# A change to a kernel

A Trainium2 kernel in raw Bass. Each change is traced through the code before it is run; then its result is given, and at the end why.

## The inputs

The reference program's inputs, by name, type and shape:

~~~text
x: float32 [2500, 256]
src: int32 [80000]
dst: int32 [80000]
L0_gnn_W_l: float32 [256, 256]
L0_gnn_W_r: float32 [256, 256]
L0_gnn_b_r: float32 [256]
L0_mix_Wq: float32 [256, 256]
L0_mix_bq: float32 [256]
L0_mix_Wk: float32 [256, 256]
L0_mix_bk: float32 [256]
L0_mix_Wv: float32 [256, 256]
L0_mix_bv: float32 [256]
L0_mix_Wo: float32 [256, 256]
L0_mix_bo: float32 [256]
L0_mix_W1: float32 [256, 1024]
L0_mix_b1: float32 [1024]
L0_mix_W2: float32 [1024, 256]
L0_mix_b2: float32 [256]
L0_mix_ln1_g: float32 [256]
L0_mix_ln1_b: float32 [256]
L0_mix_ln2_g: float32 [256]
L0_mix_ln2_b: float32 [256]
L0_ffn_attention_mask: float32 [8, 1, 1, 512]
L0_ffn_wr: float32 [256, 1]
L0_ffn_br: float32 [1]
L0_ffn_w1: float32 [256, 1024]
L0_ffn_b1: float32 [1024]
L0_ffn_w2: float32 [1024, 256]
L0_ffn_b2: float32 [256]
~~~

## The kernel

This version passes the check below. Parts that the changes do not touch are left out, as marked.

~~~python
import concourse.bass as bass
from concourse import mybir
from contextlib import ExitStack
P = 128
N = 2500
D = 256
DK = D // P
H = 1024
HK = H // P
HEADS = 8
DH = D // HEADS
HPC = P // DH
E = 80000
NT = -(-N // P)
LAST = N - (NT - 1) * P
ET = E // P
W = 4
WPB = P // W
NW = NT * WPB
WG = 5
GW = NW // WG
TPW = 2
RUN = TPW * P
ER = 64
KEYS = W * NT
WPU = 4
UPB = WPB // WPU
TPU = WPU * TPW
TPH = TPU // 2
OH = 4
EP = 125
EK = E // ER // EP
EPS = 1e-5
LO = 2.0 ** 11
KEEP = int(0.5 * N) - 1
NS = -(-KEEP // (2 * P))
SLOTS = 2 * P * NS
ROWS = ["bk", "bv", "bo", "g1", "c1", "b2", "g2", "c2", "bg", "wr", "fb2"]
CW = P + HPC
class Tile:
    def __init__(self, n, j=None):
        self.n, self.j, self.par = n, j, n % 2
        self.i = n if j is None else j * 2 + n
        self.half = n // 2 if j is None else j + n // 2
    def back(self, k):
        return Tile(self.n - k, self.j)
    def real(self):
        return self.j is not None or 0 <= self.n < NT
    def done(self, per=1):
        if self.j is None:
            return per * max(0, min(self.n + 1, NT))
        return self.i * per + per
def steps(eng, total, body):
    for n in range(5):
        body(Tile(n))
    with eng.Fori(0, 7) as j:
        body(Tile(5, j))
        body(Tile(6, j))
    for n in range(19, total):
        body(Tile(n))
def wait(eng, sem, value):
    if not isinstance(value, int) or value > 0:
        eng.wait_ge(sem, value)
def wait_apart(eng, sem, value, met):
    if not isinstance(value, int):
        value = eng.snap(eng.to_reg(value))
    eng.wait_ge(*met)
    eng.wait_ge(sem, value)
class Chain:
    def __init__(self, eng, sem, per, tile=0):
        self.eng, self.sem, self.per, self.base, self.n = eng, sem, per, tile * per, 0
    def __call__(self, ins, met=None):
        self.n += 1
        assert self.n <= self.per
        ins.then_inc(self.sem, 1)
        if met:
            wait_apart(self.eng, self.sem, self.base + self.n, met)
        else:
            self.eng.wait_ge(self.sem, self.base + self.n)
def gps_layer(nc, x, src, dst, w_l, w_r, w_q, w_k, w_v, w_o, w_1, w_2, f_1, f_2, rows, cols, out,
              xq_d, xg_d, w_d, xb_d):
    f32, f16, i32 = mybir.dt.float32, mybir.dt.float16, mybir.dt.int32
    ALU, ACT = mybir.AluOpType, mybir.ActivationFunctionType
    V, G, A, T = nc.vector, nc.gpsimd, nc.scalar, nc.tensor
    NR = len(ROWS)
    ctx = ExitStack()
    with ctx:
        def sb(name, shape, dt=f32):
            return ctx.enter_context(nc.sbuf_tensor(name, shape, dt))
        def over(held, at, shape, dt=f32):
            size, n = {f32: 4, i32: 4, f16: 2}[dt], 1
            for k in shape[1:]:
                n *= k
            end = at + -(-n * size // 4)
            v = held[0:shape[0], at:end].bitcast(dt)[:, 0:n] if dt != f32 else held[0:shape[0], at:end]
            if len(shape) == 3:
                v = v.rearrange("p (a b) -> p a b", a=shape[1])
            if len(shape) == 4:
                v = v.rearrange("p (a b c) -> p a b c", a=shape[1], b=shape[2])
            return v, end
        def sem(name):
            return ctx.enter_context(nc.semaphore(name))
# ... lines 103 to 108 left out
        wo = sb("wo", [P, DK, D])
        wl = sb("wl", [P, DK, D])
        wrr = sb("wrr", [P, DK, D])
        w1 = sb("w1", [P, DK, H])
        w2 = sb("w2", [P, HK, D])
        f1 = sb("f1", [P, DK, H])
        f2 = sb("f2", [P, HK, D])
# ... lines 116 to 120 left out
        later = sb("later", [P, P])
        iota = sb("iota", [P, P, TPH], f16)
# ... lines 123 to 131 left out
        adj_m = sb("adj", [P, NT * P])
        adj = adj_m[:, :].bitcast(f16).rearrange("p (u c d) -> p u c d", u=2, c=NT)
        dlast, at = over(adj_m, 0, [EP, EK, ER], i32)
        e_d, at = over(adj_m, at, [GW, WG, RUN], i32)
        passed, at = over(e_m, 0, [EP, EK, NW], f16)
        e_a, at = over(e_m, 0, [GW, WG, RUN], i32)
        e_b, at = over(e_m, at, [GW, WG, RUN], i32)
        e_c, at = over(e_m, at, [GW, WG, RUN], i32)
# ... lines 140 to 149 left out
        oh_s, at = over(oh_m, 0, [P, OH, 2, P * TPH], f16)
        oh_k, at = over(oh_m, at, [P, OH, 2, KEYS * TPH], f16)
# ... lines 152 to 162 left out
        xs, at = over(hid_m, 0, [P, 2, D])
        lo32, at = over(hid_m, at, [P, D])
        xt_s, at = over(hid_m, at, [P, 2, D])
        qp_s, at = over(hid_m, at, [P, 2, D])
        kb, at = over(oh_m, 0, [P, D])
        kmin, at = over(oh_m, at, [P, D])
        kexp, at = over(oh_m, at, [P, D])
        qb, at = over(oh_m, at, [P, D])
        qmin, at = over(oh_m, at, [P, D])
        qexp, at = over(oh_m, at, [P, D])
        kphi, at = over(oh_m, at, [P, 2, D])
        vv, at = over(oh_m, at, [P, 2, DK, P + 1])
        io_m = sb("io", [P, 6 * D])
        wkv, at = over(io_m, 0, [P, DK, 2 * D])
        wq, at = over(io_m, at, [P, DK, D])
        ksum = sb("ksum", [P, DK])
        kvm = sb("kvm", [P, DK, CW])
        qs, at = over(io_m, 0, [P, 2, D])
        xts, at = over(io_m, at, [P, 2, D])
        xin, at = over(io_m, at, [P, 2, D])
# ... lines 183 to 193 left out
        ht, at = over(hid_m, 0, [P, HK, P])
# ... lines 195 to 205 left out
        wall = sb("wall", [P, NT])
        xn16_m = xn16[:, :, :].rearrange("p c f -> p (c f)").bitcast(f32)
        wrow, at = over(xn16_m, 0, [P, N])
        beats, at = over(xn16_m, at, [P, 2, NT * P], f16)
        scrap, _ = over(e_m, 0, [P, 2, N], f16)
        tok = sb("tok", [P, NT, 2], f16)
        places, at = over(adj_m, 0, [P, SLOTS], f16)
        oh_r, at = over(adj_m, at, [P, 2, SLOTS], f16)
        ahead = sb("ahead", [P, NT])
        n_later = sb("n_later", [P, NT])
        rank = sb("rank", [P, NT])
        stok = sb("stok", [P, 2 * NS, 2])
        sid = sb("sid", [P, 2 * NS], i32)
        gx2, _ = over(acc_m, 0, [P, 2 * NS, 2 * D])
        x2t, at = over(e_m, 0, [P, DK, 2 * P])
        gt, at = over(e_m, at, [P, 2, HK * 2 * P])
        gt = gt.rearrange("p u (m t) -> p u m t", m=HK)
        yo, at = over(hid_m, 0, [P, 2, D])
        ws = sb("ws", [P, 2, 2])
        wt = sb("wt", [NT, P])
        bank = [ctx.enter_context(nc.psum_tensor(f"bank{i}", [P, 512], f32)) for i in range(8)]
        pT, pKV, pQ, pAcc = bank[0:2], bank[2:4], bank[4:6], bank[6:8]
        pW, pG, pX, pN, pH, pY = bank[0:2], bank[2], bank[3], bank[4], bank[5:7], bank[7]
        pS, pK = (bank[0], bank[1], bank[6]), (bank[2], bank[3], bank[7])
        pF, pR = bank[0:2] + bank[5:7], (bank[7], bank[2])
        names = """const rows_in cols_in wkv_in wq_in w_in dst_in pad vset eset epass cnt idx gat
            var rstd ln xs_ready xn_ready x16 x16c xT xTc KV kvb kc kmin kexp kphi Q qb qmin qexp
            qphi acc kvm cov flag etr ecol tot blkc oh win Aev agg num att atc aggr aggn T1 T1c OG
            og ogc ve1 r1 x1c x1p x1 gxb T2 T2c W1 rel W2 y1 ln2c ve2 r2 z1 x2c x2 ve3 r3 ln3c
            xn2 wsum w base wt wtc wd wrow tail beats beaten rank ohr sids sidc wsc ybj ranked picked T3 T3c F1 gel F2 yoc yo
            sx ssrc sdst sg soh smm sc sacc""".split()
        s = {n: sem("s_" + n) for n in names}
        s_x = [sem(f"s_xload{i}") for i in range(4)]
        s_st = [sem(f"s_xtstore{i}") for i in range(2)]
        s_sq = [sem(f"s_qstore{i}") for i in range(2)]
        s_q = [sem(f"s_qload{i}") for i in range(2)]
# ... lines 242 to 247 left out
        CH = NT // 4
        x_t = x[0:(NT - 1) * P, :].rearrange("(c p) f -> p c f", p=P)
        dst_r = dst.rearrange("(t e) -> t e", e=ER)
        src_r = src.rearrange("(t e) -> t e", e=ER)
        src_c = src.rearrange("(n a) -> n a", a=1)
        dst_c = dst.rearrange("(n a) -> n a", a=1)
        NCONST = 27
        VSET = 15
        block = ctx.enter_context(nc.Block())
        @block.sync
        def _(sp):
            sp.dma_start(dlast[:, :, :], dst.rearrange("(p k e) -> p k e", p=EP, e=ER)).then_inc(s["dst_in"], 16)
            for i in range(4):
                n = min(CH * (i + 1), NT - 1)
                sp.dma_start(xn[:, CH * i:n, :], x_t[:, CH * i:n, :]).then_inc(s_x[i], 16)
            sp.wait_ge(s["pad"], 1)
            sp.dma_start(xn[0:LAST, NT - 1, :], x[N - LAST:N, :]).then_inc(s_x[3], 16)
            for w_sb, w_in in ((wo, w_o), (wl, w_l), (wrr, w_r), (w1, w_1), (w2, w_2), (f1, f_1), (f2, f_2)):
                sp.dma_start(w_sb[:, :, :], w_in.rearrange("(k p) n -> p k n", p=P)).then_inc(s["w_in"], 16)
            def store(st):
                t = st.back(1)
                if t.real():
                    sp.wait_ge(s["xTc"], t.done())
                    sp.dma_start(xq_d[t.i, :, 0:D], xt_s[:, t.par, :]).then_inc(s_st[t.par], 16)
                t = st.back(3)
                if t.real():
                    sp.wait_ge(s["qphi"], t.done())
                    sp.dma_start(xq_d[t.i, :, D:2 * D], qp_s[:, t.par, :]).then_inc(s_sq[t.par], 16)
            steps(sp, NT + 3, store)
            for u in range(2):
                sp.wait_ge(s_st[u], 16 * NT // 2)
                sp.wait_ge(s_sq[u], 16 * NT // 2)
            sp.wait_ge(s["flag"], 1)
            fast = sp.value_load(flag[0:1, 0:1], min_val=0, max_val=1)
            with sp.If(fast == 0):
# ... lines 283 to 288 left out
            def load_store(st):
                t = st.back(-1)
                def q_of(t):
                    if t.real():
                        wait(sp, s["num"], t.back(2).done())
                        sp.dma_start(qs[:, t.par, :], xq_d[t.i, :, D:2 * D]).then_inc(s_q[t.par], 16)
                if st.j is None and st.n == 0:
# ... lines 296 to 307 left out
                if t3.real():
                    pair = (xb[:, t3.par, :], xb[:, t3.par, D:2 * D])
                    wait_apart(sp, s["base"], t3.done(), (s["flag"], 1))
                    sp.dma_start(xb_d[bass.ds(t3.i * P, P), :], pair[0]).then_inc(s_bs[t3.par], 16)
                    if t3.j is None and t3.n == NT - 1:
# ... lines 313 to 315 left out
            steps(sp, NT + 3, load_store)
            sp.wait_ge(s["wtc"], 1)
            sp.dma_start(w_d.rearrange("(c p) -> c p", p=P), wt[:, :]).then_inc(s["wd"], 16)
            sp.wait_ge(s["wd"], 16)
            sp.wait_ge(s["agg"], NT)
            sp.dma_start(wrow, w_d[0:N].partition_broadcast(P)).then_inc(s["wrow"], 16)
            sp.wait_ge(s["w_in"], 16 * 7)
            for u in range(2):
                sp.wait_ge(s_bs[u], 16 * NT // 2)
                sp.wait_ge(s_os[u], 16 * NT // 2)
                sp.wait_ge(s_sc[u], 16 * NS)
        @block.gpsimd
        def _(pool):
            link = Chain(pool, s["const"], NCONST)
            G.iota(win0[:, :], pattern=[[W, NW]], base=0, channel_multiplier=0,
                   allow_small_or_imprecise_dtypes=True).then_inc(s["eset"], 1)
            G.iota(key0[:, :], pattern=[[-KEYS * GW, WG]], base=0, channel_multiplier=-KEYS,
                   allow_small_or_imprecise_dtypes=True).then_inc(s["eset"], 1)
            G.memset(one16[:, :], 1.0).then_inc(s["eset"], 1)
            link(G.memset(minus_half[:, :], -0.5))
# ... lines 336 to 359 left out
                        allow_small_or_imprecise_dtypes=True))
            link(G.iota(tok[:, :, 1], pattern=[[1, NT]], base=0, channel_multiplier=0,
                        allow_small_or_imprecise_dtypes=True))
            link(G.iota(n_later[:, :], pattern=[[-P, NT]], base=N - 1, channel_multiplier=-1,
                        allow_small_or_imprecise_dtypes=True))
            link(G.memset(ahead[:, :], 0.0))
            for h in range(HPC):
                r = slice(h * DH, (h + 1) * DH)
                link(G.memset(same_head[r, r], 1.0))
                link(G.memset(head_of[r, h:h + 1], 1.0))
            link(G.memset(acc[:, :, :], 0.0))
            link(G.memset(dacc[:, :], 0.0))
            pool.wait_ge(s["rows_in"], 16)
            link(G.tensor_tensor(cgb[:, :], row["bg"], row["c2"], ALU.add))
            assert link.n == link.per
            with pool.Fori(0, NT) as t:
# ... lines 376 to 381 left out
                c16(G.tensor_tensor(lo32[:, :], xt, hi, ALU.subtract), met=(s["var"], 1))
                G.tensor_tensor(lo, lo32[:, :], scale_lo[:, :].broadcast_to([P, D]), ALU.mult).then_inc(s["x16"], 1)
            pool.wait_ge(s["flag"], 1)
            fast = pool.value_load(flag[0:1, 0:1], min_val=0, max_val=1)
# ... lines 386 to 391 left out
            def norm_tail(st):
                t1, t2, t3 = st.back(1), st.back(2), st.back(3)
                if t3.real():
                    pool.wait_ge(s["ve3"], t3.done())
                    G.tensor_tensor(rs[:, 2:3], ves[:, 2:3], minus_half[:, 0:1], ALU.pow).then_inc(s["r3"], 1)
                    wait_apart(pool, s["xn2"], t3.done(), (s["flag"], 1))
                    G.tensor_tensor(xb[:, t3.par, D:2 * D], x2[:, :], xb[:, t3.par, 0:D], ALU.add).then_inc(s["base"], 1)
                if t1.real():
                    pool.wait_ge(s["ve1"], t1.done())
# ... lines 401 to 404 left out
                    pool.wait_ge(s["x1c"], t1.done())
                    G.tensor_tensor(x1a[:, :], x1a[:, :], row["g1"], ALU.mult).then_inc(s["x1p"], 1)
                    pool.wait_ge(s["x1p"], t1.done())
                    wait(pool, s["T2"], t1.back(2).done())
                    wait(pool, s["ve2"], t1.back(2).done())
                    G.tensor_tensor(x1[:, t1.par, :], x1a[:, :], row["c1"], ALU.add).then_inc(s["x1"], 1)
                if t2.real():
                    pool.wait_ge(s["ve2"], t2.done())
                    G.tensor_tensor(rs[:, 1:2], ves[:, 1:2], minus_half[:, 0:1], ALU.pow).then_inc(s["r2"], 1)
                    pool.wait_ge(s["z1"], t2.done())
                    G.tensor_tensor(z1[:, :], z1[:, :], row["g2"], ALU.mult).then_inc(s["x2c"], 1)
                    pool.wait_ge(s["x2c"], t2.done())
                    wait(pool, s["w"], t2.back(1).done())
                    wait(pool, s["base"], t2.back(1).done())
                    G.tensor_tensor(x2[:, :], z1[:, :], gxb[:, t2.par, :], ALU.add).then_inc(s["x2"], 1)
            pool.wait_ge(s["const"], NCONST)
            steps(pool, NT + 3, norm_tail)
            pool.wait_ge(s["agg"], NT)
            pool.wait_ge(s["num"], NT)
            G.iota(places[:, :], pattern=[[1, SLOTS]], base=0, channel_multiplier=0,
                   allow_small_or_imprecise_dtypes=True).then_inc(s["tail"], 1)
            pool.wait_ge(s["sids"], 1)
            pool.wait_ge(s["aggr"], NT)
            for u in range(2):
                pool.wait_ge(s_bs[u], 16 * NT // 2)
            for c in range(2 * NS):
                G.indirect_dma_start(gx2[:, c, :], None, xb_d[:, :],
                                     bass.IndirectOffsetOnAxis(ap=sid[:, c:c + 1], axis=0)).then_inc(s_gx[c // 2], 16)
            for u in range(2):
                pool.wait_ge(s_os[u], 16 * NT // 2)
            for c in range(2 * NS):
                r = min(P, KEEP - c * P)
                pool.wait_ge(s["yo"], c + 1)
                G.indirect_dma_start(out[:, :], bass.IndirectOffsetOnAxis(ap=sid[0:r, c:c + 1], axis=0),
                                     yo[0:r, c % 2, :], None).then_inc(s_sc[c % 2], 16)
        @block.scalar
        def _(act):
# ... lines 442 to 447 left out
            def qkv(st):
                t = st.back(1)
                if t.real():
                    act.wait_ge(s["xT"], t.done())
                    wait(act, s["Q"], t.back(2).done())
                    if t.j is not None or t.n >= 2:
                        act.wait_ge(s_st[t.par], t.half * 16)
                    A.activation(xt_s[:, t.par, :], pT[t.par][:, 0:D], ACT.Copy).then_inc(s["xTc"], 1)
                t = st.back(2)
                if t.real():
                    act.wait_ge(s["Q"], t.done())
                    wait(act, s["qphi"], t.back(1).done())
                    for m in range(DK):
                        i = A.activation(qb[:, m * P:(m + 1) * P], pQ[t.par][:, m * P:(m + 1) * P], ACT.Identity,
                                         bias=bq[:, m:m + 1])
                    i.then_inc(s["qb"], 1)
                    act.wait_ge(s["kmin"], t.done())
                    wait(act, s["kphi"], t.back(1).done())
                    A.activation(kexp[:, :], kmin[:, :], ACT.Exp).then_inc(s["kexp"], 1)
                    act.wait_ge(s["qmin"], t.done())
                    A.activation(qexp[:, :], qmin[:, :], ACT.Exp).then_inc(s["qexp"], 1)
            steps(act, NT + 2, qkv)
            def adj_out(a, w):
                act.wait_ge(s["win"], a.i * UPB + w + 1)
                if w == 0:
                    wait(act, s["num"], a.back(2).done())
                A.activation(adj[:, a.par, :, w * WPU * W:(w + 1) * WPU * W],
                             pW[w % 2][:, 0:WPU * KEYS].rearrange("p (d c) -> p c d", c=NT), ACT.Copy).then_inc(s["Aev"], 1)
# ... lines 476 to 484 left out
                def relu(half):
                    act.wait_ge(s["W1"], t2.i * 2 + half + 1)
                    for m in range(half * HK // 2, (half + 1) * HK // 2):
                        i = A.activation(ht[:, m, :], pH[half][:, (m % 4) * P:(m % 4 + 1) * P], ACT.Relu,
                                         bias=b1c[:, m:m + 1])
                    i.then_inc(s["rel"], 1)
# ... lines 491 to 499 left out
                if a.real():
                    adj_out(a, 2)
                if a.real():
                    for w in range(3, UPB):
                        adj_out(a, w)
            steps(act, NT + 2, mix)
            for c in range(NT):
                r = min(P, N - c * P)
                act.wait_ge(s["beats"], c + 1)
                wait(act, s["beaten"], c - 1)
                A.activation(scrap[0:r, c % 2, 0:N - c * P],
                             beats[0:r, c % 2, c * P:N], ACT.Copy, accum_out=ahead[0:r, c:c + 1]).then_inc(s["beaten"], 1)
            for q in range(NS):
                act.wait_ge(s["T3"], q + 1)
                A.activation(x2t[:, :, :].rearrange("p k q -> p (k q)"), pX[:, :], ACT.Copy).then_inc(s["T3c"], 1)
                for m in range(HK):
                    if m % 2 == 0:
                        act.wait_ge(s["F1"], q * HK // 2 + m // 2 + 1)
                    if m == 0:
                        wait(act, s["F2"], (q - 1) * 2)
                    i = A.activation(gt[:, q % 2, m, :], pF[m // 2][:, m % 2 * 2 * P:(m % 2 + 1) * 2 * P],
                                     ACT.Gelu_apprx_tanh, bias=fb1c[:, m:m + 1])
                    if m % 2 == 1:
                        i.then_inc(s["gel"], 1)
        @block.vector
        def _(dve):
# ... lines 526 to 533 left out
            for q in range(4):
# ... lines 535 to 544 left out
                if q == 0:
                    dve.wait_ge(s["cnt"], 1)
                    V.tensor_scalar(gidx[:, :], pT[0][0:GW, 0:WG], float((E - RUN) // ER), None,
                                    ALU.min).then_inc(s["idx"], 1)
            dve.wait_ge(s["rstd"], 1)
            e_f = [e[:, :, :].bitcast(f32) for e in (e_a, e_b, e_c, e_d)]
            def sources():
                dve.wait_ge(s["gat"], 16 * 2 * WG)
                link(V.tensor_scalar(e_c[:, :, :], e_a[:, :, :], 7, None, ALU.logical_shift_right))
                link(V.tensor_scalar(e_d[:, :, :], e_a[:, :, :], P - 1, None, ALU.bitwise_and))
            def edge_keys():
                link(V.tensor_copy(e_f[0], e_d[:, :, :]))
                for g in range(WG):
                    i = V.tensor_scalar(e_f[3][:, g, :], e_b[:, g, :], float(NT), key0[:, g:g + 1], ALU.mult, ALU.add)
                link(i)
            def count_found():
                link(V.tensor_tensor(e_f[3], e_f[3], e_c[:, :, :], ALU.add))
                link(V.tensor_scalar(e_f[1], e_f[3], 0.0, None, ALU.is_ge))
                V.scalar_tensor_tensor(out=e_f[2].rearrange("p a b -> p (a b)"),
                                       in0=e_f[3].rearrange("p a b -> p (a b)"), scalar=float(KEYS),
                                       in1=e_f[1].rearrange("p a b -> p (a b)"),
                                       op0=ALU.is_lt, op1=ALU.mult, accum_out=cov[:, :]).then_inc(s["cov"], 1)
            edge_work = {4: sources, NT: edge_keys, NT + 1: count_found}
            def qkv(st):
                if st.real():
                    t = st
                    xt = xn[:, bass.ds(t.i, 1), :].rearrange("p a f -> p (a f)")
                    m = mv[:, bass.ds(t.i, 1), 0:1].rearrange("p a f -> p (a f)")
                    r = rstd[:, bass.ds(t.i, 1)]
                    wait(dve, s["xT"], t.back(2).done())
                    V.tensor_scalar(xs[:, t.par, :], xt, m, r, ALU.subtract, ALU.mult).then_inc(s["xs_ready"], 1)
                    V.tensor_scalar(xt, xt, m, r, ALU.subtract, ALU.mult).then_inc(s["xn_ready"], 1)
                    if t.j is None and t.n == 0:
                        dve.wait_ge(s["rows_in"], 16)
                    if t.j is None and t.n == 2:
                        dve.wait_ge(s["rstd"], 2)
                t = st.back(3)
                if t.real():
                    dve.wait_ge(s["kexp"], t.done())
                    wait(dve, s["acc"], t.back(2).done())
                    V.scalar_tensor_tensor(out=kphi[:, t.par, :], in0=kb[:, :], scalar=0.0, in1=kexp[:, :],
                                           op0=ALU.max, op1=ALU.add).then_inc(s["kphi"], 1)
                    dve.wait_ge(s["qexp"], t.done())
                    if t.j is not None or t.n >= 2:
                        dve.wait_ge(s_sq[t.par], t.half * 16)
                    V.scalar_tensor_tensor(out=qp_s[:, t.par, :], in0=qb[:, :], scalar=0.0, in1=qexp[:, :],
                                           op0=ALU.max, op1=ALU.add).then_inc(s["qphi"], 1)
                t = st.back(2)
                if t.real():
                    dve.wait_ge(s["KV"], t.done())
                    wait(dve, s["kphi"], t.back(1).done())
                    V.tensor_tensor(kb[:, :], pKV[t.par][:, 0:D], row["bk"], ALU.add).then_inc(s["kc"], 1)
                    wait(dve, s["acc"], t.back(2).done())
                    V.tensor_tensor(vv[:, t.par, :, 0:P], pKV[t.par][:, D:2 * D].rearrange("p (k f) -> p k f", k=DK),
                                    row["bv"].rearrange("p (k f) -> p k f", k=DK), ALU.add).then_inc(s["kvb"], 1)
                    dve.wait_ge(s["kc"], t.done())
                    wait(dve, s["kexp"], t.back(1).done())
                    V.tensor_scalar(kmin[:, :], kb[:, :], 0.0, None, ALU.min).then_inc(s["kmin"], 1)
                    dve.wait_ge(s["qb"], t.done())
                    wait(dve, s["qexp"], t.back(1).done())
                    V.tensor_scalar(qmin[:, :], qb[:, :], 0.0, None, ALU.min).then_inc(s["qmin"], 1)
                if st.j is None and st.n in edge_work:
                    edge_work[st.n]()
# ... lines 608 to 691 left out
            def statistics(lk, n, r, out_sem):
                lk(V.bn_stats(bn[:, n, :], r), met=(s["kvm"], 1))
                lk(V.bn_aggr(mvs[:, n, :], bn[:, n, :]))
                V.tensor_scalar(ves[:, n:n + 1], mvs[:, n, 1:2], EPS, None, ALU.add).then_inc(out_sem, 1)
            def after_attention(t):
                lk = Chain(dve, s["ogc"], 4, t.i)
                dve.wait_ge(s["OG"], t.done())
                V.tensor_tensor(r1[:, :], pN[:, 0:D], row["bo"], ALU.add).then_inc(s["ogc"], 1)
                dve.wait_ge(s_xi[t.par], (t.half + 1) * 16)
                wait(dve, s["gxb"], t.back(1).done())
                V.tensor_tensor(gx[:, :], pN[:, D:2 * D], xin[:, t.par, :], ALU.add).then_inc(s["og"], 1)
                lk.n = 1
                dve.wait_ge(s["ogc"], lk.base + 1)
                lk(V.tensor_tensor(r1[:, :], r1[:, :], xn[:, bass.ds(t.i, 1), :].rearrange("p a f -> p (a f)"), ALU.add))
                statistics(lk, 0, r1[:, :], s["ve1"])
            def norm1(t):
                dve.wait_ge(s["r1"], t.done())
                wait(dve, s["x1"], t.back(1).done())
                V.tensor_scalar(x1a[:, :], r1[:, :], mvs[:, 0, 0:1], rs[:, 0:1], ALU.subtract, ALU.mult).then_inc(s["x1c"], 1)
            def after_ff(t):
                lk = Chain(dve, s["ln2c"], 3, t.i)
                dve.wait_ge(s["W2"], t.done())
                V.tensor_tensor(r2[:, :], pY[:, 0:D], row["b2"], ALU.add).then_inc(s["y1"], 1)
                dve.wait_ge(s["y1"], t.done())
                dve.wait_ge(s["x1"], t.done())
                lk(V.tensor_tensor(r2[:, :], r2[:, :], x1[:, t.par, :], ALU.add))
                lk(V.bn_stats(bn[:, 1, :], r2[:, :]), met=(s["kvm"], 1))
                lk(V.bn_aggr(mvs[:, 1, :], bn[:, 1, :]))
                V.tensor_scalar(ves[:, 1:2], mvs[:, 1, 1:2], EPS, None, ALU.add).then_inc(s["ve2"], 1)
            def norm2(t):
                dve.wait_ge(s["r2"], t.done())
                wait(dve, s["x2"], t.back(1).done())
                V.tensor_scalar(z1[:, :], r2[:, :], mvs[:, 1, 0:1], rs[:, 1:2], ALU.subtract, ALU.mult).then_inc(s["z1"], 1)
            def stats3(t):
                lk = Chain(dve, s["ln3c"], 2, t.i)
                dve.wait_ge(s["x2"], t.done())
                statistics(lk, 2, x2[:, :], s["ve3"])
            def norm3(t):
                dve.wait_ge(s["r3"], t.done())
                wait(dve, s["base"], t.back(2).done())
                if t.j is not None or t.n >= 2:
                    dve.wait_ge(s_bs[t.par], t.half * 16)
                    dve.wait_ge(s_os[t.par], t.half * 16)
                V.tensor_scalar(xb[:, t.par, 0:D], x2[:, :], mvs[:, 2, 0:1], rs[:, 2:3], ALU.subtract, ALU.mult).then_inc(s["xn2"], 1)
                dve.wait_ge(s["xn2"], t.done())
                V.tensor_tensor_reduce(out=yb[:, :], in0=xb[:, t.par, 0:D], in1=row["wr"], scale=1.0, scalar=0.0,
                                       op0=ALU.mult, op1=ALU.add, accum_out=wraw[:, :]).then_inc(s["wsum"], 1)
                dve.wait_ge(s["wsum"], t.done())
                V.tensor_tensor(wall[:, bass.ds(t.i, 1)], wraw[:, :], br, ALU.add).then_inc(s["w"], 1)
# ... lines 741 to 771 left out
            steps(dve, NT + 3, mix)
            dve.wait_ge(s["wt"], 1)
            V.tensor_copy(wt[:, :], pX[0:NT, 0:P]).then_inc(s["wtc"], 1)
            dve.wait_ge(s["agg"], NT)
            V.memset(beats[:, :, N:NT * P], 0.0)
            dve.wait_ge(s["wrow"], 16)
            for c in range(NT):
                r = min(P, N - c * P)
                lo, hi = c * P, c * P + r
                wait(dve, s["beaten"], c - 1)
                wait(dve, s["ranked"], c - 1)
                me = wall[0:r, c:c + 1]
                i = V.scalar_tensor_tensor(out=beats[0:r, c % 2, lo:hi], in0=wrow[0:r, lo:hi], scalar=me,
                                           in1=later[0:r, 0:r], op0=ALU.is_le, op1=ALU.mult)
                if hi < N:
                    i = V.tensor_scalar(beats[0:r, c % 2, hi:N], wrow[0:r, hi:N], me, None, ALU.is_le)
                i.then_inc(s["beats"], 1)
            rl = Chain(dve, s["rank"], 2)
            dve.wait_ge(s["beaten"], NT)
            rl(V.tensor_tensor(rank[:, :], n_later[:, :], ahead[:, :], ALU.subtract))
            dve.wait_ge(s["ranked"], NT)
            rl(V.tensor_tensor(rank[:, :], rank[:, :], pN[:, 0:NT], ALU.add))
            dve.wait_ge(s["tail"], 1)
            for c in range(NT):
                r = min(P, N - c * P)
                wait(dve, s["picked"], c - 1)
                V.tensor_scalar(oh_r[0:r, c % 2, :], places[0:r, :], rank[0:r, c:c + 1], None,
                                ALU.is_equal).then_inc(s["ohr"], 1)
            dve.wait_ge(s["picked"], NT)
            V.tensor_copy(stok[:, :, :].rearrange("p c a -> p (c a)"), pY[:, 0:4 * NS]).then_inc(s["sidc"], 1)
            dve.wait_ge(s["sidc"], 1)
            V.scalar_tensor_tensor(out=sid[:, :], in0=stok[:, :, 1], scalar=float(P), in1=stok[:, :, 0],
                                   op0=ALU.mult, op1=ALU.add).then_inc(s["sids"], 1)
            for q in range(NS):
                wk = Chain(dve, s["wsc"], 1, q)
                dve.wait_ge(s_gx[q], 32)
                wait(dve, s["yo"], 2 * q)
                for u in range(2):
                    if u:
                        dve.wait_ge(s["ybj"], 2 * q + 1)
                    i = V.tensor_tensor_reduce(out=yb[:, :], in0=gx2[:, 2 * q + u, 0:D], in1=row["wr"], scale=1.0,
                                               scalar=0.0, op0=ALU.mult, op1=ALU.add, accum_out=ws[:, 0, u:u + 1])
                    i.then_inc(s["ybj"], 1)
                dve.wait_ge(s["ybj"], 2 * q + 2)
                wk(V.tensor_scalar(ws[:, 1, :], ws[:, 0, :], br, None, ALU.add))
                for u in range(2):
                    c = 2 * q + u
                    dve.wait_ge(s["F2"], c + 1)
                    wait(dve, s_sc[u], 16 * q)
                    V.tensor_tensor(yo[:, u, :], pR[u][:, 0:D], row["fb2"], ALU.add).then_inc(s["yoc"], 1)
                    dve.wait_ge(s["yoc"], c + 1)
                    V.scalar_tensor_tensor(out=yo[:, u, :], in0=yo[:, u, :], scalar=ws[:, 1, u:u + 1],
                                           in1=gx2[:, c, D:2 * D], op0=ALU.mult, op1=ALU.add).then_inc(s["yo"], 1)
        @block.tensor
        def _(pe):
# ... lines 827 to 836 left out
            def qkv(st):
                t = st.back(1)
                if t.real():
                    pe.wait_ge(s["xs_ready"], t.done())
                    wait(pe, s["xTc"], t.back(2).done())
                    for k in range(DK):
                        i = T.transpose(pT[t.par][:, k * P:(k + 1) * P], xs[:, t.par, k * P:(k + 1) * P], ident[:, :])
                    i.then_inc(s["xT"], 1)
                t = st.back(2)
                if t.real():
                    pe.wait_ge(s["xTc"], t.done())
                    wait(pe, s["kvb"], t.back(2).done())
                    for k in range(DK):
                        i = T.matmul(pKV[t.par][:, :], xt_s[:, t.par, k * P:(k + 1) * P], wkv[:, k, :],
                                     start=(k == 0), stop=(k == DK - 1))
                    i.then_inc(s["KV"], 1)
                    wait(pe, s["qb"], t.back(2).done())
                    for m in range(DK):
                        for k in range(DK):
                            i = T.matmul(pQ[t.par][:, m * P:(m + 1) * P], wq[:, k, m * P:(m + 1) * P],
                                         xt_s[:, t.par, k * P:(k + 1) * P], start=(k == 0), stop=(k == DK - 1))
                    i.then_inc(s["Q"], 1)
                t = st.back(3)
                if t.real():
                    r = LAST if t.j is None and t.n == NT - 1 else P
                    pe.wait_ge(s["kphi"], t.done())
                    for k in range(DK):
                        i = T.matmul(pAcc[k][:, 0:P + 1], kphi[0:r, t.par, k * P:(k + 1) * P], vv[0:r, t.par, k, :],
                                     start=(t.j is None and t.n == 0), stop=(t.j is None and t.n == NT - 1))
                    i.then_inc(s["acc"], 1)
            steps(pe, NT + 3, qkv)
            pe.wait_ge(s["cov"], 1)
            pe.wait_ge(s["const"], NCONST)
            T.matmul(pQ[0][:, 0:1], ones[0:GW, :], cov[:, :], start=True, stop=True).then_inc(s["tot"], 1)
            pe.wait_ge(s["kvm"], 1)
            for g in range(WG):
# ... lines 873 to 880 left out
            with pe.If(fast == 0):
                with pe.Fori(0, ET) as e:
                    wait_apart(pe, s["sg"], (e + 1) * 16, (s["flag"], 1))
                    with pe.Fori(0, NT) as b:
                        pe.wait_ge(s["soh"], e * NT + b + 1)
                        T.matmul(pG[:, :], oh_e[:, :], msg[:, :], start=True, stop=True)
                        T.matmul(pN[:, 0:1], oh_e[:, :], one16[:, :], start=True, stop=True).then_inc(s["smm"], 1)
            pe.wait_ge(s["w_in"], 16 * 7)
            pe.wait_ge(s["kvm"], 1)
            pe.wait_ge(s["x16"], NT)
            pe.wait_ge(s["vset"], VSET)
            def window(a, w):
                pe.wait_ge(s["oh"], a.i * UPB + w + 1)
                if w >= 2 or a.j is not None or a.n > 0:
                    pe.wait_ge(s["Aev"], a.i * UPB + w - 1)
                for v in range(WPU):
                    for j in range(TPW):
                        h, e = divmod(v * TPW + j, TPH)
                        i = T.matmul(pW[w % 2][:, v * KEYS:(v + 1) * KEYS], oh_s[:, w % OH, h, :, e],
                                     oh_k[:, w % OH, h, :, e], start=(j == 0), stop=(j == TPW - 1))
                i.then_inc(s["win"], 1)
            def to_hidden(w_sb, xt, out_sem):
                for m in range(HK):
                    for k in range(DK):
                        i = T.matmul(pH[m // 4][:, (m % 4) * P:(m % 4 + 1) * P], w_sb[:, k, m * P:(m + 1) * P],
                                     xt[:, k, :], start=(k == 0), stop=(k == DK - 1))
                    if m % 4 == 3:
                        i.then_inc(out_sem, 1)
            def from_hidden(w_sb, h, in_sem, t, out_sem):
                for m in range(HK):
                    pe.wait_ge(in_sem, t.i * 2 + m // 4 + 1)
                    i = T.matmul(pY[:, 0:D], h[:, m, :], w_sb[:, m, :], start=(m == 0), stop=(m == HK - 1))
                i.then_inc(out_sem, 1)
            def mix(st):
# ... lines 915 to 955 left out
                if a.real():
# ... lines 957 to 965 left out
                    for c in range(NT):
                        i = T.matmul(pG[:, :], adj[:, a.par, c, :], xn16[:, c, :], start=(c == 0), stop=(c == NT - 1))
                    i.then_inc(s["agg"], 1)
                    for c in range(NT):
                        i = T.matmul(pN[:, DK * CW:DK * CW + 1], adj[:, a.par, c, :], one16[:, :], start=(c == 0),
                                     stop=(c == NT - 1))
                    i.then_inc(s["num"], 1)
            steps(pe, NT + 2, mix)
            pe.wait_ge(s["w"], NT)
            pe.wait_ge(s["T1c"], NT)
            pe.wait_ge(s["T2c"], NT)
            T.transpose(pX[0:NT, 0:P], wall[:, :], ident[:, :]).then_inc(s["wt"], 1)
            pe.wait_ge(s["og"], NT)
            for c in range(NT):
                r = min(P, N - c * P)
                pe.wait_ge(s["beats"], c + 1)
                for b in range(c, NT):
                    i = T.matmul(pN[:, b:b + 1], beats[0:r, c % 2, b * P:(b + 1) * P], one16[0:r, :],
                                 start=(c == 0 and b == 0), stop=(c == NT - 1))
                i.then_inc(s["ranked"], 1)
            pe.wait_ge(s["y1"], NT)
            for c in range(NT):
                r = min(P, N - c * P)
                pe.wait_ge(s["ohr"], c + 1)
                for b in range(2 * NS):
                    i = T.matmul(pY[:, 2 * b:2 * b + 2], oh_r[0:r, c % 2, b * P:(b + 1) * P], tok[0:r, c, :],
                                 start=(c == 0 and b == 0), stop=(c == NT - 1 and b == 2 * NS - 1))
                i.then_inc(s["picked"], 1)
            pe.wait_ge(s["wtc"], 1)
            pe.wait_ge(s["sidc"], 1)
            pe.wait_ge(s["Aev"], NT * UPB)
            pe.wait_ge(s["rel"], NT * 2)
            pe.wait_ge(s["aggr"], NT)
            def second_layer(q):
                for u in range(2):
                    wait(pe, s["yoc"], 2 * (q - 1) + u + 1)
                    for m in range(HK):
                        if u == 0 and m % 2 == 0:
                            pe.wait_ge(s["gel"], q * HK // 2 + m // 2 + 1)
                        i = T.matmul(pR[u][:, 0:D], gt[:, q % 2, m, u * P:(u + 1) * P], f2[:, m, :],
                                     start=(m == 0), stop=(m == HK - 1))
                    i.then_inc(s["F2"], 1)
            for q in range(NS):
                pe.wait_ge(s_gx[q], 32)
                wait(pe, s["T3c"], q)
                for k in range(DK):
                    for u in range(2):
                        i = T.transpose(pX[:, (k * 2 + u) * P:(k * 2 + u + 1) * P],
                                        gx2[:, 2 * q + u, k * P:(k + 1) * P], ident[:, :])
                i.then_inc(s["T3"], 1)
                if q:
                    second_layer(q - 1)
                pe.wait_ge(s["T3c"], q + 1)
                for m in range(HK):
                    if m % 2 == 0:
                        wait(pe, s["gel"], (q - 1) * HK // 2 + m // 2 + 1)
                    for k in range(DK):
                        i = T.matmul(pF[m // 2][:, m % 2 * 2 * P:(m % 2 + 1) * 2 * P], f1[:, k, m * P:(m + 1) * P],
# ... lines 1024 to 1027 left out
def kernel(**inputs):
# ... lines 1029 to 1045 left out
    for name, v in given:
        v = np.ascontiguousarray(v)
        arrays["in_" + name] = v
        args.append(nc.dram_tensor("in_" + name, v.shape, mybir.dt.from_np(v.dtype), kind="ExternalInput").ap())
    args.append(nc.dram_tensor("out_0", (N, D), mybir.dt.float32, kind="ExternalOutput").ap())
    args.append(nc.dram_tensor("xq_d", (NT, P, 2 * D), mybir.dt.float32, kind="Internal").ap())
    args.append(nc.dram_tensor("xg_d", (NT * P, 2 * D), mybir.dt.float16, kind="Internal").ap())
    args.append(nc.dram_tensor("w_d", (NT * P,), mybir.dt.float32, kind="Internal").ap())
    args.append(nc.dram_tensor("xb_d", (NT * P, 2 * D), mybir.dt.float32, kind="Internal").ap())
# ... lines 1055 to 1058 left out
~~~

## The check

Each version is built for the chip and then run in the instruction-level simulator with its race detector on. The run must end, and the outputs must be finite and agree with the reference within bounds. A version can fail by a data race, a semaphore race, a deadlock, NaN or inf, wrong values, a read of memory that it has not written, or a refusal by the build. The simulator fills memory that was never written with NaN and refuses most reads of bytes that still belong to an earlier tile.

## Change 1, to the kernel above

~~~diff
--- before.py
+++ after.py
@@ -34,7 +34,7 @@
 LO = 2.0 ** 11
 KEEP = int(0.5 * N) - 1
 NS = -(-KEEP // (2 * P))
-SLOTS = 2 * P * NS
+BY_ACT = 12
 ROWS = ["bk", "bv", "bo", "g1", "c1", "b2", "g2", "c2", "bg", "wr", "fb2"]
 CW = P + HPC
 class Tile:
@@ -209,12 +209,20 @@
         beats, at = over(xn16_m, at, [P, 2, NT * P], f16)
         scrap, _ = over(e_m, 0, [P, 2, N], f16)
         tok = sb("tok", [P, NT, 2], f16)
-        places, at = over(adj_m, 0, [P, SLOTS], f16)
-        oh_r, at = over(adj_m, at, [P, 2, SLOTS], f16)
+        oh_r, at = over(adj_m, 0, [P, NT // TPH, P * TPH], f16)
+        oh_r = oh_r.rearrange("p g (n j) -> p g n j", j=TPH)
+        oh_b, at = over(adj_m, at, [P, NT, 2 * NS], f16)
+        tok_b, at = over(adj_m, at, [P, NT, 2 * 2 * NS], f16)
+        tok_b = tok_b.rearrange("p c (a b) -> p c a b", a=2)
+        ranki, at = over(adj_m, at, [P, 3, NT], i32)
+        rankh, at = over(adj_m, at, [P, 2, NT], f16)
         ahead = sb("ahead", [P, NT])
+        ahead2 = sb("ahead2", [P, NT])
         n_later = sb("n_later", [P, NT])
         rank = sb("rank", [P, NT])
-        stok = sb("stok", [P, 2 * NS, 2])
+        iota_b = sb("iota_b", [P, 2 * NS], f16)
+        stok = sb("stok", [P, 2, 2 * NS])
+        sidf = sb("sidf", [P, 2 * NS])
         sid = sb("sid", [P, 2 * NS], i32)
         gx2, _ = over(acc_m, 0, [P, 2 * NS, 2 * D])
         x2t, at = over(e_m, 0, [P, DK, 2 * P])
@@ -232,7 +240,7 @@
             var rstd ln xs_ready xn_ready x16 x16c xT xTc KV kvb kc kmin kexp kphi Q qb qmin qexp
             qphi acc kvm cov flag etr ecol tot blkc oh win Aev agg num att atc aggr aggn T1 T1c OG
             og ogc ve1 r1 x1c x1p x1 gxb T2 T2c W1 rel W2 y1 ln2c ve2 r2 z1 x2c x2 ve3 r3 ln3c
-            xn2 wsum w base wt wtc wd wrow tail beats beaten rank ohr sids sidc wsc ybj ranked picked T3 T3c F1 gel F2 yoc yo
+            xn2 wsum w base wt wtc wd wrow beats beaten rank sids sidc wsc ybj ranked picked T3 T3c F1 gel F2 yoc yo f_in rint ohb
             sx ssrc sdst sg soh smm sc sacc""".split()
         s = {n: sem("s_" + n) for n in names}
         s_x = [sem(f"s_xload{i}") for i in range(4)]
@@ -251,7 +259,7 @@
         src_r = src.rearrange("(t e) -> t e", e=ER)
         src_c = src.rearrange("(n a) -> n a", a=1)
         dst_c = dst.rearrange("(n a) -> n a", a=1)
-        NCONST = 27
+        NCONST = 29
         VSET = 15
         block = ctx.enter_context(nc.Block())
         @block.sync
@@ -262,8 +270,8 @@
                 sp.dma_start(xn[:, CH * i:n, :], x_t[:, CH * i:n, :]).then_inc(s_x[i], 16)
             sp.wait_ge(s["pad"], 1)
             sp.dma_start(xn[0:LAST, NT - 1, :], x[N - LAST:N, :]).then_inc(s_x[3], 16)
-            for w_sb, w_in in ((wo, w_o), (wl, w_l), (wrr, w_r), (w1, w_1), (w2, w_2), (f1, f_1), (f2, f_2)):
-                sp.dma_start(w_sb[:, :, :], w_in.rearrange("(k p) n -> p k n", p=P)).then_inc(s["w_in"], 16)
+            weights = {2: (wo, w_o), 3: (wl, w_l), 4: (wrr, w_r), NT - 1: (w1, w_1), NT: (w2, w_2),
+                       NT + 1: (f1, f_1), NT + 2: (f2, f_2)}
             def store(st):
                 t = st.back(1)
                 if t.real():
@@ -273,6 +281,10 @@
                 if t.real():
                     sp.wait_ge(s["qphi"], t.done())
                     sp.dma_start(xq_d[t.i, :, D:2 * D], qp_s[:, t.par, :]).then_inc(s_sq[t.par], 16)
+                if st.j is None and st.n in weights:
+                    w_sb, w_in = weights[st.n]
+                    sp.dma_start(w_sb[:, :, :], w_in.rearrange("(k p) n -> p k n", p=P)).then_inc(
+                        s["w_in" if st.n <= NT else "f_in"], 16)
             steps(sp, NT + 3, store)
             for u in range(2):
                 sp.wait_ge(s_st[u], 16 * NT // 2)
@@ -319,7 +331,6 @@
             sp.wait_ge(s["wd"], 16)
             sp.wait_ge(s["agg"], NT)
             sp.dma_start(wrow, w_d[0:N].partition_broadcast(P)).then_inc(s["wrow"], 16)
-            sp.wait_ge(s["w_in"], 16 * 7)
             for u in range(2):
                 sp.wait_ge(s_bs[u], 16 * NT // 2)
                 sp.wait_ge(s_os[u], 16 * NT // 2)
@@ -363,6 +374,9 @@
             link(G.iota(n_later[:, :], pattern=[[-P, NT]], base=N - 1, channel_multiplier=-1,
                         allow_small_or_imprecise_dtypes=True))
             link(G.memset(ahead[:, :], 0.0))
+            link(G.memset(ahead2[:, :], 0.0))
+            link(G.iota(iota_b[:, :], pattern=[[1, 2 * NS]], base=0, channel_multiplier=0,
+                        allow_small_or_imprecise_dtypes=True))
             for h in range(HPC):
                 r = slice(h * DH, (h + 1) * DH)
                 link(G.memset(same_head[r, r], 1.0))
@@ -419,10 +433,6 @@
                     G.tensor_tensor(x2[:, :], z1[:, :], gxb[:, t2.par, :], ALU.add).then_inc(s["x2"], 1)
             pool.wait_ge(s["const"], NCONST)
             steps(pool, NT + 3, norm_tail)
-            pool.wait_ge(s["agg"], NT)
-            pool.wait_ge(s["num"], NT)
-            G.iota(places[:, :], pattern=[[1, SLOTS]], base=0, channel_multiplier=0,
-                   allow_small_or_imprecise_dtypes=True).then_inc(s["tail"], 1)
             pool.wait_ge(s["sids"], 1)
             pool.wait_ge(s["aggr"], NT)
             for u in range(2):
@@ -503,7 +513,7 @@
                     for w in range(3, UPB):
                         adj_out(a, w)
             steps(act, NT + 2, mix)
-            for c in range(NT):
+            for c in range(BY_ACT):
                 r = min(P, N - c * P)
                 act.wait_ge(s["beats"], c + 1)
                 wait(act, s["beaten"], c - 1)
@@ -564,7 +574,7 @@
                                        in0=e_f[3].rearrange("p a b -> p (a b)"), scalar=float(KEYS),
                                        in1=e_f[1].rearrange("p a b -> p (a b)"),
                                        op0=ALU.is_lt, op1=ALU.mult, accum_out=cov[:, :]).then_inc(s["cov"], 1)
-            edge_work = {4: sources, NT: edge_keys, NT + 1: count_found}
+            edge_work = {0: sources, 1: edge_keys, NT - 1: count_found}
             def qkv(st):
                 if st.real():
                     t = st
@@ -778,30 +788,44 @@
             for c in range(NT):
                 r = min(P, N - c * P)
                 lo, hi = c * P, c * P + r
-                wait(dve, s["beaten"], c - 1)
+                wait(dve, s["beaten"], min(c - 1, BY_ACT))
                 wait(dve, s["ranked"], c - 1)
                 me = wall[0:r, c:c + 1]
+                add = {} if c < BY_ACT else {"accum_out": ahead[0:r, c:c + 1]}
                 i = V.scalar_tensor_tensor(out=beats[0:r, c % 2, lo:hi], in0=wrow[0:r, lo:hi], scalar=me,
-                                           in1=later[0:r, 0:r], op0=ALU.is_le, op1=ALU.mult)
-                if hi < N:
+                                           in1=later[0:r, 0:r], op0=ALU.is_le, op1=ALU.mult, **add)
+                if hi < N and c < BY_ACT:
                     i = V.tensor_scalar(beats[0:r, c % 2, hi:N], wrow[0:r, hi:N], me, None, ALU.is_le)
+                elif hi < N:
+                    i = V.tensor_scalar(beats[0:r, c % 2, hi:N], wrow[0:r, hi:N], me, None, ALU.is_le, ALU.add,
+                                        accum_out=ahead2[0:r, c:c + 1])
                 i.then_inc(s["beats"], 1)
-            rl = Chain(dve, s["rank"], 2)
-            dve.wait_ge(s["beaten"], NT)
+            rl = Chain(dve, s["rank"], 3)
+            dve.wait_ge(s["beaten"], BY_ACT)
+            dve.wait_ge(s["beats"], NT)
+            rl(V.tensor_tensor(ahead[:, :], ahead[:, :], ahead2[:, :], ALU.add))
             rl(V.tensor_tensor(rank[:, :], n_later[:, :], ahead[:, :], ALU.subtract))
             dve.wait_ge(s["ranked"], NT)
             rl(V.tensor_tensor(rank[:, :], rank[:, :], pN[:, 0:NT], ALU.add))
-            dve.wait_ge(s["tail"], 1)
-            for c in range(NT):
-                r = min(P, N - c * P)
-                wait(dve, s["picked"], c - 1)
-                V.tensor_scalar(oh_r[0:r, c % 2, :], places[0:r, :], rank[0:r, c:c + 1], None,
-                                ALU.is_equal).then_inc(s["ohr"], 1)
-            dve.wait_ge(s["picked"], NT)
-            V.tensor_copy(stok[:, :, :].rearrange("p c a -> p (c a)"), pY[:, 0:4 * NS]).then_inc(s["sidc"], 1)
-            dve.wait_ge(s["sidc"], 1)
-            V.scalar_tensor_tensor(out=sid[:, :], in0=stok[:, :, 1], scalar=float(P), in1=stok[:, :, 0],
-                                   op0=ALU.mult, op1=ALU.add).then_inc(s["sids"], 1)
+            dve.wait_ge(s["num"], NT)
+            ri = Chain(dve, s["rint"], 4)
+            ri(V.tensor_copy(ranki[:, 0, :], rank[:, :]))
+            V.tensor_scalar(ranki[:, 1, :], ranki[:, 0, :], P - 1, None, ALU.bitwise_and)
+            ri(V.tensor_scalar(ranki[:, 2, :], ranki[:, 0, :], 7, None, ALU.logical_shift_right))
+            ri(V.tensor_copy(rankh[:, :, :], ranki[:, 1:3, :]))
+            V.tensor_tensor(oh_r[:, :, :, :], iota[:, :, :].unsqueeze(1).broadcast_to([P, NT // TPH, P, TPH]),
+                            rankh[:, 0, :].rearrange("p (g j) -> p g j", j=TPH).unsqueeze(2).broadcast_to(
+                                [P, NT // TPH, P, TPH]), ALU.is_equal)
+            ri(V.tensor_tensor(oh_b[:, :, :], iota_b[:, :].unsqueeze(1).broadcast_to([P, NT, 2 * NS]),
+                               rankh[:, 1, :].unsqueeze(2).broadcast_to([P, NT, 2 * NS]), ALU.is_equal))
+            V.tensor_tensor(tok_b[:, :, :, :], oh_b[:, :, :].unsqueeze(2).broadcast_to([P, NT, 2, 2 * NS]),
+                            tok[:, :, :].unsqueeze(3).broadcast_to([P, NT, 2, 2 * NS]), ALU.mult).then_inc(s["ohb"], 1)
+            dve.wait_ge(s["picked"], 1)
+            sl = Chain(dve, s["sidc"], 2)
+            sl(V.tensor_copy(stok[:, :, :].rearrange("p a b -> p (a b)"), pY[:, 0:4 * NS]))
+            sl(V.scalar_tensor_tensor(out=sidf[:, :], in0=stok[:, 1, :], scalar=float(P), in1=stok[:, 0, :],
+                                      op0=ALU.mult, op1=ALU.add))
+            V.tensor_scalar(sid[:, :], sidf[:, :], float(N - 1), None, ALU.min).then_inc(s["sids"], 1)
             for q in range(NS):
                 wk = Chain(dve, s["wsc"], 1, q)
                 dve.wait_ge(s_gx[q], 32)
@@ -885,7 +909,7 @@
                         pe.wait_ge(s["soh"], e * NT + b + 1)
                         T.matmul(pG[:, :], oh_e[:, :], msg[:, :], start=True, stop=True)
                         T.matmul(pN[:, 0:1], oh_e[:, :], one16[:, :], start=True, stop=True).then_inc(s["smm"], 1)
-            pe.wait_ge(s["w_in"], 16 * 7)
+            pe.wait_ge(s["w_in"], 16 * 5)
             pe.wait_ge(s["kvm"], 1)
             pe.wait_ge(s["x16"], NT)
             pe.wait_ge(s["vset"], VSET)
@@ -984,18 +1008,18 @@
                                  start=(c == 0 and b == 0), stop=(c == NT - 1))
                 i.then_inc(s["ranked"], 1)
             pe.wait_ge(s["y1"], NT)
+            pe.wait_ge(s["ohb"], 1)
             for c in range(NT):
                 r = min(P, N - c * P)
-                pe.wait_ge(s["ohr"], c + 1)
-                for b in range(2 * NS):
-                    i = T.matmul(pY[:, 2 * b:2 * b + 2], oh_r[0:r, c % 2, b * P:(b + 1) * P], tok[0:r, c, :],
-                                 start=(c == 0 and b == 0), stop=(c == NT - 1 and b == 2 * NS - 1))
-                i.then_inc(s["picked"], 1)
+                i = T.matmul(pY[:, 0:4 * NS], oh_r[0:r, c // TPH, :, c % TPH],
+                             tok_b[0:r, c, :, :].rearrange("p a b -> p (a b)"), start=(c == 0), stop=(c == NT - 1))
+            i.then_inc(s["picked"], 1)
             pe.wait_ge(s["wtc"], 1)
             pe.wait_ge(s["sidc"], 1)
             pe.wait_ge(s["Aev"], NT * UPB)
             pe.wait_ge(s["rel"], NT * 2)
             pe.wait_ge(s["aggr"], NT)
+            pe.wait_ge(s["f_in"], 16 * 2)
             def second_layer(q):
                 for u in range(2):
                     wait(pe, s["yoc"], 2 * (q - 1) + u + 1)
~~~

### Trace

1. The hunks, in order.
 - Constants: `SLOTS` goes, `BY_ACT = 12` arrives.
 - SBUF: `places` and the two-slot `oh_r` go. `oh_r`, `oh_b`, `tok_b`, `ranki` and `rankh` are laid over `adj_m`. New tensors are `ahead2`, `iota_b` and `sidf`, and `stok` is turned.
 - Semaphores: `tail`, `ohr` go; `f_in`, `rint`, `ohb` arrive. `NCONST` goes from 27 to 29.
 - SP: the seven weight loads move into `store`, split over `w_in` and `f_in`; the closing `w_in` wait goes.
 - Pool: two constants added; the `places` iota with its `agg` and `num` waits goes.
 - Act: the `beaten` loop covers 12 chunks.
 - Vector: `edge_work` moves to steps 0, 1 and 19. Chunks 12 to 19 sum on this engine. The rank selection is rebuilt.
 - PE: `w_in` waits 80; the `pY` group becomes one matmul per chunk; an `f_in` wait is added.

2. Sizes: NT = 20, LAST = 68, KEEP = 1249, NS = 5, TPH = 4. In 4-byte words, `oh_r` is 5*512/2 = 1280, `oh_b` 100, `tok_b` 200, `ranki` 60, `rankh` 20. The sum is 1660 of the 2560 in `adj_m`. New separate tensors add only 20+5+10 words per partition.

3. Who else still holds `adj_m`? The PE reads `adj` in the `agg` and `num` matmuls. The vector queue waits `s["agg"]` at NT before `beats` and `dve.wait_ge(s["num"], NT)` before `ranki`. Act's writes of `adj` precede those matmuls. The overlay is therefore free, and Pool no longer touches it.

4. Weights: `weights` has keys 2, 3, 4, 19, 20, 21, 22. `steps` gives `j is None` for 0 to 4 and 19 to 22, so all seven issue once. Those with `st.n <= NT` are five, giving 80 on `w_in`; two give 32 on `f_in`. The PE waits 16*5 before the mix and 16*2 before `second_layer` and the f1 matmuls. Both are full totals. The PE still meets every load.

5. Constants: two new `link` calls match 27 + 2 = 29. `ahead2` and `iota_b` reach the vector engine at the latest through Pool's `const` wait, then `base`. The first vector write to `ahead` is far behind `kvm`.

6. Does moving `sources` to step 0 deadlock on `gat`? The vector queue increments `idx` in the `q == 0` pass, ahead of `qkv`. The issue of the gathers is left out. The earlier version waited for them at step 4, so they cannot follow the complete 20-trip x16 loop that needs `xn_ready`; a dependence on steps 0 to 3 would have to sit in left-out lines. The printed lines show no cycle. `passed` shares `e_m` with the gather targets, but `idx` already sits behind `cnt`, the matmul that consumes it.

7. The chain order of `sources`, `edge_keys`, `count_found` is the same, with the same number of `link` calls. `key0` comes from the first Pool iotas, whose `eset` wait on the vector engine is not printed. `cov` is now raised at step 19, and the PE waits for it after `qkv`.

8. Beats slots. At c = 2 the wait is `beaten` 1 and `ranked` 1. At c = 12 it is `beaten` 11, so Act has finished chunk 10 in slot 0. At c = 13 it is `min(12, 12)` = 12, so chunk 11 is finished. At c = 19 it is `beaten` 12, which can be met, and `ranked` 18 covers the PE. Act writes `ahead` columns 0 to 11, the vector engine columns 12 to 19. At c = 19, hi = 2500 = N, so only the first instruction runs and `ahead2` column 19 keeps its memset.

9. Accumulators: the `scalar_tensor_tensor` form is the one `cov` uses, with fp32 `accum_out`. The `tensor_scalar` form passes `ALU.add` as op1 with no second scalar. The Trainium skill's vector page names a `tensor_scalar` form that writes out its accumulator; it does not say how op1 is read there. The sums are counts below 2500.

10. Rank lines: `rl` makes three calls with per 3, and `ri` four with per 4. `ranki[:, 1, :]` carries no increment, but the shift behind it on the same queue does, and the cast waits for that. `oh_r` stands in front of `oh_b` in the same way, and `ohb` follows both.

11. Padding partitions 68 to 127 of column 19: `n_later` is 67 - p, that is -1 to -60, `ahead` is 0, and `beats[:, :, N:NT * P]` makes `pN` 0. So rank is negative there. The and gives 127 down to 68. The logical shift of int32 -1 by 7 gives 2^25 - 1, which exceeds fp16's range when cast into `rankh`. Is this an infinity that matters? Compared with `iota_b` it yields 0, `tok_b` is 0 times a finite number, and the matmul takes `oh_r[0:r]`, `tok_b[0:r]` with r = 68. No output reads it. The open risk is a check of intermediate values, or a cast that does not saturate.

12. Operand shapes: `oh_r` is written as [5, 128, 4], against `iota` with a zero step on the first dim and `rankh` with steps 4, 0, 1. `tok_b` is [20, 2, 10] against steps 10, 0, 1 and 2, 1, 0. Each has three free dims, which the vector page's three 3-D patterns hold.

13. Selection: for rank 300, `rankh` holds 44 and 2. The one-hot row puts the token on `pY` partition 44, columns 2 and 12. `stok[:, 0, 2]` is then the partition and `stok[:, 1, 2]` the chunk, so `sidf` is 128*c + p. `gx2` chunk 2, row 44 is slot 300, the old layout. Ranks are a permutation, so slots 0 to 1279 are all filled. The `pY` group starts at c = 0 and stops at c = 19, over 20 columns each time, in one bank, after `y1` NT.

14. `sidc` now reaches 2. The PE's wait for 1 is met only by the `stok` copy, which finishes the read of `pY`; the second increment waits for the first. Pool's `sids` follows the clamp. `picked` is raised once and waited at 1.

15. The counts, overlays and selection close. The riskiest new access is the fp16 cast of the padding's shifted rank, closed for the outputs by `oh_r[0:r, c // TPH, :, c % TPH]`. A stop on an infinity on the way stays possible but depends on how casts and checks are handled. The forecast is a pass, with E as the main alternative.

Verdict before the run: it passes the check (chance of passing: 60 in 100).

### Result

The version produced NaN or inf.

~~~text
NonfiniteError: adj has 600 nonfinite elements, 2.34375%
~~~

## Trying a fix

Step 11 found this fault. `rankh[:, 1, :]` broadcast to `[P, NT, 2 * NS]` has 25600 elements, and 60 padding partitions times 10 copies give the 600 nonfinite ones in `adj`. Clamping negative ranks before the bit operations supplies finite halves; `0:r` still excludes those rows.

~~~diff
--- before.py
+++ after.py
@@ -810,5 +810,5 @@
             dve.wait_ge(s["num"], NT)
             ri = Chain(dve, s["rint"], 4)
-            ri(V.tensor_copy(ranki[:, 0, :], rank[:, :]))
+            ri(V.tensor_scalar(ranki[:, 0, :], rank[:, :], 0.0, None, ALU.max))
             V.tensor_scalar(ranki[:, 1, :], ranki[:, 0, :], P - 1, None, ALU.bitwise_and)
             ri(V.tensor_scalar(ranki[:, 2, :], ranki[:, 0, :], 7, None, ALU.logical_shift_right))
~~~

Real ranks are not negative, so the clamp leaves them alone, while the padding's -1 to -60 become 0 and shift to 0. Every value cast into `rankh` is then finite. The padding now matches slot 0, but both matmul operands stop at row 68. No count or space total changes. The main risk is a second fault behind this one, above all the `ALU.add` accumulation into `ahead2`, whose sums the message does not confirm. Chance of passing: 77 in 100.

The patched version passed the check.

The run passes, so the clamp removes the nonfinite values, and the outputs, whose selection uses the sums into `ahead2`, agree with the reference within bounds. The message names only `adj`, but 600 elements at 2.34375% make an access of 25600 elements, which fits the read of `rankh[:, 1, :]` in the `oh_b` compare. The patch removes the infinities where they arise, gives up no overlap and no part of the change, and needs no other place mended. It changes values on the padding only, which no output reads, so it meets the check and leaves the results as they would be. It was not run on a chip.

## Why change 1 failed

The rule comes from the check and the message: nonfinite values that a vector instruction on the way, such as the `oh_b` compare, reads as floats fail the run, even if no output uses them. Before the change the compare read the fp32 `rank[0:r, c:c + 1]` directly, so it left the padding out, and nothing cast the padding's negative ranks.

On a chip the value would do no harm: neither inf nor a saturated number equals 0 to 9, and the matmul reads only `oh_r[0:r]` and `tok_b[0:r]` with r = 68. Not run on a chip.

The trace in hindsight. Step 11 reached the value and left it unresolved. Its "No output reads it." is true but does not settle the check, which also covers inf read on the way. The printed compare reads `rankh[:, 1, :]` over all partitions, before `oh_r[0:r, c // TPH, :, c % TPH]` restricts anything. No order of the engines changes that value, so only a cast that saturates could have kept the operands finite.

Step 15 named the same risk again and still forecast a pass. That forecast is the false step; the clamp alone turned the failing version into the patched version that passes.

Step 12 cites the vector page for the three 3-D patterns; the wording is on the page about scalar operands. Step 9 cites the vector page for a `tensor_scalar` form that writes out its accumulator; that form is named on the SBUF page, while the vector page speaks only of an op that does so. Of the deciding steps, 3, 4, 8 and 13 hold.

To carry over. When a change casts computed values to a narrower format, work out their range on every partition that the instructions touch, padding included, and test it against the check on intermediate values as well as against what the outputs read.
